# A change to a kernel

A Trainium2 kernel in raw Bass. Each change is traced through the code before it is run; then its result is given, and at the end why.

## The inputs

From the reference program:

~~~python
kernel_name = 'mk_dlrm_tower_d1_rec_r8_01dc1e'
~~~

The reference program's inputs, by name, type and shape:

~~~text
dense_ctx: float32 [1024, 16]
ids: int32 [1024, 32]
tbl_0: float32 [125000, 16]
tbl_1: float32 [1250, 16]
tbl_2: float32 [1000, 16]
tbl_3: float32 [125000, 16]
tbl_4: float32 [125000, 16]
tbl_5: float32 [1250, 16]
tbl_6: float32 [12500, 16]
tbl_7: float32 [1250, 16]
tbl_8: float32 [1000, 16]
tbl_9: float32 [1000, 16]
tbl_10: float32 [1250, 16]
tbl_11: float32 [125000, 16]
tbl_12: float32 [1250, 16]
tbl_13: float32 [12500, 16]
tbl_14: float32 [1250, 16]
tbl_15: float32 [1250, 16]
tbl_16: float32 [1000, 16]
tbl_17: float32 [1000, 16]
tbl_18: float32 [12500, 16]
tbl_19: float32 [125000, 16]
tbl_20: float32 [125000, 16]
tbl_21: float32 [1250, 16]
tbl_22: float32 [125000, 16]
tbl_23: float32 [125000, 16]
tbl_24: float32 [12500, 16]
tbl_25: float32 [125000, 16]
tbl_26: float32 [125000, 16]
tbl_27: float32 [125000, 16]
tbl_28: float32 [12500, 16]
tbl_29: float32 [125000, 16]
tbl_30: float32 [12500, 16]
tbl_31: float32 [1000, 16]
W_top1: float32 [272, 512]
b_top1: float32 [512]
W_top2: float32 [512, 256]
b_top2: float32 [256]
W_top3: float32 [256, 1]
L0_rec_W0: float32 [128, 1024]
L0_rec_b0: float32 [128]
L0_rec_W1: float32 [128, 2048]
L0_rec_b1: float32 [128]
L0_rec_W2: float32 [128, 2048]
L0_rec_b2: float32 [128]
~~~

## The kernel

This version passes the check below. Parts that the changes do not touch are left out, as marked.

~~~python
from contextlib import ExitStack
import concourse.bass as bass
from concourse import mybir
ALU = mybir.AluOpType
AXIS = mybir.AxisListType
ACT = mybir.ActivationFunctionType
F32 = mybir.dt.float32
F32R = mybir.dt.float32r
I32 = mybir.dt.int32
U32 = mybir.dt.uint32
P = 128
FIELDS = 32
EMBED = 16
HALF = 64
QUAD = 4
COLS = QUAD * P
TILES_PER_BLOCK = EMBED // QUAD
ITEM = 2
GROUP = 4
CHUNKS = FIELDS * HALF // P
GROUPS = CHUNKS // GROUP
ITEMS = CHUNKS // ITEM
XROWS = FIELDS + FIELDS // 2
# ... lines 24 to 26 left out
RUN = 8
WRAP = FIELDS - 2
BYTES = 4
TOP1, TOP2 = 512, 256
def number(t):
    return TILES_PER_BLOCK * t[0] + t[1]
def after(t, n):
    return (t[0], t[1] + n)
def uses_of_parity(t):
    return TILES_PER_BLOCK // 2 * t[0] + t[1] // 2 + 1
# ... lines 37 to 62 stand in the diff
def units_to(unit, layers=(1, 2, 3)):
# ... lines 64 to 74 stand in the diff
        self.steady = [len(of_kind(SLOT, kind)) for kind in (WHOLE, *SPLIT)]
        assert all(TILES_PER_BLOCK * n % ring == 0 for n, ring in zip(self.steady, RING))
    def items(self, s):
# ... lines 78 to 89 stand in the diff
            return self.before(kind, number(s)) + self.rank(s, item)
        return TILES_PER_BLOCK * self.steady[kind] * s[0] + self.before(kind, s[1]) + self.rank(s, item)
    def place(self, s, item, ring):
        kind = self.kind(s, item)
        if isinstance(s[0], int):
            return self.entry(s, item) % ring[kind]
        return (self.before(kind, s[1]) + self.rank(s, item)) % ring[kind]
def dlrm_tower(nc, dense_ctx, ids, tables, w_top1, b_top1, w_top2, b_top2, w_top3,
               w0, b0, w1, b1, w2, b2, xcols, out):
    batch = ids.shape[0]
    BLOCKS = batch // P
    TILES = BLOCKS * TILES_PER_BLOCK
    assert len(tables) == FIELDS
    plan = Plan(TILES)
    LAST0, LAST1, LAST2 = (0, GROUP // ITEM - 1), (1, ITEMS - 1), (2, ITEMS - 1)
    with ExitStack() as ctx:
        def sb(name, shape, dt=F32):
            return ctx.enter_context(nc.sbuf_tensor(name, shape, dt))
        def sb_at(name, shape, dt=F32):
            size = BYTES
            for n in shape[1:]:
                size *= n
            tensor = sb(name, shape, dt)
            return tensor, nc.sbuf_base - size
        def over(name, shape, dt, address):
            return nc.alloc_sbuf_tensor_at(name, shape, dt, offset=address)
        def ps(name, shape):
            return ctx.enter_context(nc.psum_tensor(name, shape, F32))
        def sem(name):
            return ctx.enter_context(nc.semaphore(name))
        w0T = sb("w0T", [P, GROUP, P])
        w0T_tail = sb("w0T_tail", [P, P], F32R)
        w1T = sb("w1T", [P, CHUNKS, P])
        w2T_high = sb("w2T_high", [P, CHUNKS, P], F32R)
        w2T_low = sb("w2T_low", [P, CHUNKS, P], F32R)
        wt3 = sb("wt3", [P, TOP2 // P])
        dense_parts = sb("dense_parts", [P, batch], F32R)
        wt_dense_parts = sb("wt_dense_parts", [P, TOP1], F32R)
        ident = sb("ident", [P, P])
        bias0 = sb("bias0", [P, 1])
        bias1 = sb("bias1", [P, 1])
        bias_kept = sb("bias_kept", [P, 1])
        bias_last = sb("bias_last", [P, 1])
        neg_last = sb("neg_last", [P, 1])
        last_tiles = sb("last_tiles", [P, 1])
        bt1 = sb("bt1", [P, TOP1 // P])
        bt2 = sb("bt2", [P, TOP2 // P])
        ids_sb = sb("ids_sb", [P, BLOCKS, FIELDS], I32)
        ids_now = sb("ids_now", [P, FIELDS], I32)
# ... lines 139 to 150 stand in the diff
                         for kind in SPLIT]
        unsplit, low = [None], [None]
        for kind in SPLIT:
            unsplit.append([])
            low.append([])
            for r in range(RING[kind]):
                raw, raw_at = sb_at(f"unsplit{kind}{r}", [P, ITEM, COLS])
                unsplit[kind].append(raw)
                low[kind].append(over(f"low{kind}{r}", [P, ITEM, COLS], F32R, raw_at))
        kept = [sb(f"kept{p}", [P, COLS]) for p in range(KEPT)]
        acc_kept = sb("acc_kept", [P, COLS])
        acc_last = sb("acc_last", [P, COLS])
# ... lines 163 to 169 stand in the diff
        wt1_low = over("wt1_low", WT, F32R, shifted_at)
        wt1_high = over("wt1_high", WT, F32R, shifted_at + 2 * TOP1 * BYTES)
        wt2 = over("wt2", WT, F32, emb_at)
        wt2_low = over("wt2_low", WT, F32R, emb_at)
        wt2_high = over("wt2_high", WT, F32R, four_times_at)
        hidden1 = over("hidden1", [P, 2 * TOP1 // P, TOP1], F32, spread_at[0])
        hidden1_low = over("hidden1_low", [P, 2 * TOP1 // P, TOP1], F32R, spread_at[0])
        hidden1_high = over("hidden1_high", [P, 2 * TOP1 // P, TOP1], F32R, spread_at[0] + 2 * TOP1 // P * TOP1 * BYTES)
        y0 = ps("y0", [P, COLS])
        y1 = ps("y1", [P, COLS])
        y2 = [ps(f"y2_{p}", [P, COLS]) for p in range(2)]
        h0 = ps("h0", [P, COLS])
        part = ps("part", [P, COLS])
        h1 = ps("h1", [P, COLS])
        xT = ps("xT", [P, COLS])
        prep = [bank[:, :].rearrange("p (a b) -> p a b", b=P) for bank in y2]
        s_ids = sem("s_ids")
        s_w0 = sem("s_w0")
        s_w1 = sem("s_w1")
        s_w2 = sem("s_w2")
        s_ordered = sem("s_ordered")
        s_dense = sem("s_dense")
        s_biases = sem("s_biases")
        s_wt1 = sem("s_wt1")
# ... lines 194 to 200 stand in the diff
        s_turned = sem("s_turned")
        s_stored = sem("s_stored")
        s_w_high = sem("s_w_high")
        s_tail_w = sem("s_tail_w")
        s_clear = sem("s_clear")
        s_denseT = sem("s_denseT")
# ... lines 207 to 215 left out
        s_xcols = sem("s_xcols")
# ... lines 217 to 219 left out
        s_first_rows = sem("s_first_rows")
# ... lines 221 to 225 left out
        s_low = [None] + [sem(f"s_low{kind}") for kind in SPLIT]
# ... lines 227 to 229 left out
        s_used = [sem(f"s_used{kind}") for kind in (WHOLE, *SPLIT)]
        s_tail = sem("s_tail")
        s_tail_high = sem("s_tail_high")
        s_tail_low = sem("s_tail_low")
        s_tail_used = sem("s_tail_used")
# ... lines 235 to 241 left out
        s_top_high = sem("s_top_high")
        s_top_low = sem("s_top_low")
# ... lines 244 to 249 left out
        w1_raw = flat(spread[0][:, 0:6, :])
        w2_raw = flat(spread[0][:, 6:12, :])
        w0_raw = flat(spread[0][:, 12:14, :])
        w0_wide = flat(spread[1][:, 9:13, :])
        w0_dist = flat(spread[0][:, 14:16, :])
        w_turned = [flat(prod[r][:, :, :]) for r in range(4)]
        dense_wide = flat(spread[1][:, 0:2, :]).rearrange("p (n c) -> p n c", c=P)
        wt_dense = spread[1][:, 2, :]
# ... lines 258 to 264 stand in the diff
                     (1, 1, 0): y1, (1, 1, 1): h0, (1, 1, 2): part, (1, 1, 3): h1,
                     (2, 0, 0): xT, (2, 0, 1): y0, (2, 1, 0): xT, (2, 1, 1): y0,
                     (3, 0, 0): y2[0], (3, 1, 0): y2[1]}
        PREP_GROUPS = 2 + 2 * GROUPS
        block = ctx.enter_context(nc.Block())
        @block.sync
        def _(sp):
            sp.dma_start(ids_sb[:, :, :], ids.rearrange("(n p) f -> p n f", p=P)).then_inc(s_ids, 16)
            sp.dma_start(w0_raw, w0[:, :]).then_inc(s_w0, 16)
            ALL, MORE = FIELDS * HALF, (CHUNKS + WRAP - FIELDS) * HALF
            for to, of in ((slice(0, ALL), slice(0, ALL)), (slice(ALL, ALL + MORE), slice(0, MORE))):
                sp.dma_start(w1_raw[0:HALF, to], w1[HALF:P, of]).then_inc(s_w1, 16)
                sp.dma_start(w1_raw[HALF:P, to], w1[0:HALF, of]).then_inc(s_w1, 16)
            for to, of in ((slice(0, ALL), slice(0, ALL)), (slice(ALL, ALL + MORE), slice(0, MORE))):
                sp.dma_start(w2_raw[:, to], w2[:, of]).then_inc(s_w2, 16)
            for to, of in ((bias0[HALF:P, :], b0[HALF:P]), (bias1[0:HALF, :], b1[HALF:P]),
                           (bias_kept[0:HALF, :], b0[0:HALF]), (bias_kept[HALF:P, :], b1[0:HALF]),
                           (bias_last[:, :], b2)):
                sp.dma_start(to, of.rearrange("(p a) -> p a", a=1)).then_inc(s_biases, 16)
            def store_x(t):
                sp.wait_ge(s_xrows, number(t) + 1)
                sp.dma_start(xcols[number(t)], xrows[:, :]).then_inc(s_xcols, 16)
            def load_shifted(t):
                x = xcols[number(t)]
                sp.wait_ge(s_xcols, 16 * (number(t) + 1))
                for j in range(GROUP):
                    sp.dma_start(shifted[FIELDS * j:FIELDS * (j + 1), :, :],
                                 bass.AP(x.tensor, x.offset + GROUP * j * COLS,
                                         [[COLS, FIELDS], [1, GROUP * COLS]])
                                 ).then_inc(s_shifted, 16)
                for j in range(GROUP):
                    sp.dma_start(shifted_tail[FIELDS * j:FIELDS * (j + 1), :],
                                 x[FIELDS // 2:XROWS, :]).then_inc(s_shifted_tail, 16)
            def load_spread(t, g):
                x = xcols[number(t)]
                k = t[1]
                if not (isinstance(t[0], int) and number(t) < 2):
                    item = (2, GROUP // ITEM * (g + 1) - 1)
                    sp.wait_ge(s_made[plan.kind(after(t, -1), item)], plan.entry(after(t, -1), item) + 1)
# ... lines 304 to 323 left out
            sp.wait_ge(s_xcols, 16)
# ... lines 325 to 329 left out
            sp.wait_ge(s_first, 2 * len(FIRST_ORDER))
            sp.wait_ge(s_xcols, 16 * 2)
# ... lines 332 to 339 left out
            with sp.Fori(0, BLOCKS - 1) as i:
                for k in range(START, START + TILES_PER_BLOCK):
                    load_factors((i, k + 1))
            load_factors((BLOCKS - 1, START + 1))
            load_spread((BLOCKS - 1, START + 1), GROUPS - 1)
            sp.wait_ge(s_made[WHOLE], plan.entry((BLOCKS - 1, TILES_PER_BLOCK - 2), LAST0) + 1)
            sp.dma_start(wt1[:, :].rearrange("p (c n) -> p c n", n=TOP1),
                         w_top1[0:2 * P, :].rearrange("(c p) n -> p c n", p=P)).then_inc(s_wt1, 16)
            sp.wait_ge(s_four, TILES)
            sp.dma_start(wt2[:, :].rearrange("p (c n) -> p c n", n=TOP2),
                         w_top2.rearrange("(c p) n -> p c n", p=P)).then_inc(s_wt2, 16)
            for n in range(2):
                sp.wait_ge(s_row, n + 1)
                sp.dma_start(out.rearrange("b a -> a b")[:, TOP1 * n:TOP1 * (n + 1)],
                             y_rows[n][0:1, :]).then_inc(s_out, 16)
            sp.wait_ge(s_out, 32)
        @block.gpsimd
        def _(pool):
            pool.memset(ident[:, :], 0.0).then_inc(s_ones, 1)
# ... lines 359 to 365 stand in the diff
                pool.wait_ge(s_now, b + 1)
                pool.sem_inc(s_block, 1)
            def begin(b):
                pool.wait_ge(s_looked, 16 * FIELDS * b)
                pool.wait_ge(s_emb, b)
                next_ids(b)
            def look_up(f):
                pool.indirect_dma_start(
                    out=looked_up[:, f, :], out_offset=None, in_=tables[f][:, :],
                    in_offset=bass.IndirectOffsetOnAxis(ap=ids_now[:, f:f + 1].bitcast(U32), axis=0),
                ).then_inc(s_looked, 16)
            def split_low(s, item):
                e, kind = plan.entry(s, item), BY_POOL
                pool.wait_ge(s_high[kind], e + 1)
# ... lines 380 to 396 stand in the diff
                            look_up(FIELDS // TILES_PER_BLOCK * quarter + left.pop(0))
# ... lines 398 to 405 stand in the diff
                for f in left:
                    look_up(FIELDS // TILES_PER_BLOCK * quarter + f)
            next_ids(0)
# ... lines 409 to 421 stand in the diff
            with pool.Fori(0, BLOCKS - 2) as i:
                for k in range(START, START + TILES_PER_BLOCK):
                    slot((i, k))
            for k in range(START, 2 * TILES_PER_BLOCK + 1):
                slot((BLOCKS - 2, k))
        @block.tensor
        def _(pe):
            def turn(n, chunks, rows, source):
                if n >= 2:
                    pe.wait_ge(s_stored, n - 1)
                for c in range(chunks):
                    last = pe.transpose(prep[n % 2][0:rows, c, :], source(c), ident[:, :])
                last.then_inc(s_turned, 1)
            def turn_dense():
                pe.wait_ge(s_dense, 16 * 2 * P // COPY)
                for b in range(BLOCKS):
                    last = pe.transpose((y0, y1)[b // GROUP][:, P * (b % GROUP):P * (b % GROUP + 1)], dense_wide[:, b, :],
                                        ident[:, :])
                last.then_inc(s_denseT, 1)
# ... lines 441 to 456 left out
            def turn_x(t):
                pe.wait_ge(s_four, number(t) + 1)
                if not (isinstance(t[0], int) and number(t) == 0):
                    pe.wait_ge(s_xrows, number(t))
                    pe.wait_ge(s_made[WHOLE], plan.entry(after(t, -2), LAST0) + 1)
                for e in range(QUAD):
                    last = pe.transpose(xT[:, P * e:P * (e + 1)],
                                        four_times[:, e, :, :].rearrange("p a f -> p (a f)"), ident[:, :])
                last.then_inc(s_xT, 1)
# ... lines 466 to 474 left out
            def multiply(s, item):
# ... lines 476 to 480 left out
                if kind == WHOLE:
                    z = prod[plan.place(s, item, RING)]
                    pe.wait_ge(s_made[kind], e + 1)
                    for c in range(ITEM):
                        w = (w0T, w1T)[layer][:, ITEM * n + c, :]
                        last = pe.matmul(y[:, :], w, z[:, c, :], start=(n == 0 and c == 0),
                                         stop=(item in (LAST0, LAST1) and c == ITEM - 1))
                    last.then_inc(s_used[kind], 1)
# ... lines 489 to 495 left out
            def multiply_low(s, item):
                layer, n = item
                if item == TAIL:
                    pe.wait_ge(s_tail_low, number(s) + 2)
                    pe.matmul(y0[:, :], w0T_tail[:, :], tail_parts[:, :], start=False, stop=False).then_inc(s_tail_used, 1)
# ... lines 501 to 503 left out
                pe.wait_ge(s_low[kind], plan.entry(s, item) + 1)
                for c in range(ITEM):
                    last = pe.matmul(accumulator(s, layer)[:, :], w2T_high[:, ITEM * n + c, :],
                                     z[:, c, :], start=False, stop=(item == LAST2 and c == ITEM - 1))
                last.then_inc(s_used[kind], 1)
            def slot(s, between={}):
                items = plan.items(s)
                nxt = after(s, 2)
                turn_after = (2, 4) if (2, 4) in items else TURN_AFTER.get(number(s))
                waiting = None
                for item in items:
                    if item != TAIL:
# ... lines 516 to 518 left out
                    waiting = item if item == TAIL or plan.kind(s, item) != WHOLE else None
                    if item in between:
                        first_unit(between[item])
                    if item == turn_after and (not isinstance(s[0], int) or number(nxt) < TILES):
                        if waiting and item == items[-1]:
# ... lines 524 to 530 left out
            def turn_rotated(t, n, c):
                pe.wait_ge(s_rotated, len(FIRST_ORDER) * t + n + 1)
                for e in range(QUAD):
                    last = pe.transpose(first_shifted[t][c][:, P * e:P * (e + 1)], rotated[t][c][:, P * e:P * (e + 1)],
                                        ident[:, :])
                last.then_inc(s_first, 1)
            for n, c in enumerate(FIRST_ORDER):
# ... lines 538 to 544 stand in the diff
            with pe.Fori(0, BLOCKS - 1) as i:
                for k in range(START, START + TILES_PER_BLOCK):
                    slot((i, k))
            def three_passes(y, w_high, w_low, z_high, z_low, start=False, stop=False):
                pe.matmul(y, w_high, z_high, start=start, stop=False)
                pe.matmul(y, w_low, z_high, start=False, stop=False)
                return pe.matmul(y, w_high, z_low, start=False, stop=stop)
            def top1(unit, col):
                _, n, m = unit
                rows = slice(TOP1 * n, TOP1 * (n + 1))
                cols = slice(TOP1 * col + P * m, TOP1 * col + P * (m + 1))
                return three_passes(unit_bank[unit][:, :], wt1_high[:, cols], wt1_low[:, cols],
                                    z_high[n][col][:, :], z_low[col][:, rows], stop=(col == 1))
            def top1_dense(unit):
                _, n, m = unit
                pe.matmul(unit_bank[unit][:, :], wt_dense_parts[:, P * m:P * (m + 1)],
                          dense_parts[:, TOP1 * n:TOP1 * (n + 1)], start=True, stop=False)
            def top2(unit):
                _, n, m = unit
                pe.wait_ge(s_hidden_low, TOP1 // P * (n + 1))
# ... lines 565 to 567 left out
                for c in range(TOP1 // P):
                    cols = slice(TOP2 * c + P * m, TOP2 * c + P * (m + 1))
                    of = TOP1 // P * n + c
                    last = three_passes(unit_bank[unit][:, :], wt2_high[:, cols], wt2_low[:, cols],
                                        hidden1_high[:, of, :], hidden1_low[:, of, :],
                                        start=(c == 0), stop=(c == TOP1 // P - 1))
                last.then_inc(s_top, 1)
            def top3(unit):
                _, n, _ = unit
                pe.wait_ge(s_relu, units_to((2, n, 1), (1, 2)))
                pe.wait_ge(s_sum2, TILES - 1 + n + 1)
                for c in range(TOP2 // P):
                    last = pe.matmul(unit_bank[unit][0:1, :], wt3[:, c:c + 1], prod[2 * n + c][:, 0, :],
                                     start=(c == 0), stop=(c == TOP2 // P - 1))
                last.then_inc(s_top, 1)
            def first_unit(unit):
                if unit == (1, 0, 0):
                    pe.wait_ge(s_top_high, 3)
                    pe.wait_ge(s_top_low, 3)
                    pe.wait_ge(s_kept1, TILES)
# ... lines 588 to 594 left out
            pe.wait_ge(s_made[plan.kind((BLOCKS - 1, TILES_PER_BLOCK), LAST2)],
# ... lines 596 to 614 left out
        def _(act):
            TOP_HIGH_AFTER = {(TILES - 1, (2, 2)): (0, 1), (TILES - 1, (2, 3)): (2,), (TILES - 1, (2, 4)): (3,),
                              (TILES, (2, 4)): (4,)}
            RELU_AFTER = {(TILES, (2, 3)): (1, 0, 0), (TILES, (2, 5)): (1, 0, 1), (TILES, (2, 7)): (1, 0, 2)}
            for r, (raw, s_w, landed) in enumerate(((w1_raw, s_w1, 64), (w1_raw, s_w1, 64), (w2_raw, s_w2, 32), (w2_raw, s_w2, 32))):
                act.wait_ge(s_w, landed)
                for half in range(2):
                    first = (2 * GROUP * (r % 2) + CHUNKS * half) * HALF
                    last = act.copy(w_turned[r].rearrange("p (c h i j) -> p h c i j", h=2, i=HALF // RUN, j=RUN)[:, half],
                                    bass.AP(raw.tensor, raw.offset + first,
# ... lines 625 to 631 stand in the diff
            act.wait_ge(s_dense, 16 * 2 * P // COPY)
            act.copy(wt_dense_parts[:, :], wt_dense).then_inc(s_dense_high, 1)
            def take_rows(t):
                b = t[0] + t[1] // TILES_PER_BLOCK
                act.wait_ge(s_looked, 16 * FIELDS * (b + 1))
                act.copy(emb[:, :, :], looked_up[:, :, :]).then_inc(s_emb, 1)
            def repeat_fields(t):
                q = t[1] % TILES_PER_BLOCK
                act.wait_ge(s_emb, t[0] + t[1] // TILES_PER_BLOCK + 1)
                act.wait_ge(s_xT, number(t))
                act.copy(four_times[:, :, :, :],
                         emb[:, :, QUAD * q:QUAD * (q + 1)].rearrange("p f e -> p e f").unsqueeze(2).to_broadcast(
                             [P, QUAD, GROUP, FIELDS])).then_inc(s_four, 1)
            def take_x(t):
                act.wait_ge(s_xT, number(t) + 1)
                act.wait_ge(s_xcols, 16 * number(t))
                act.copy(xrows[:, :], xT[0:XROWS, :]).then_inc(s_xrows, 1)
            def go_on(h, y, half, bias, s_h):
                lanes = slice(half * HALF, half * HALF + HALF)
                for to in (slice(0, HALF), slice(HALF, P)):
                    last = act.activation(h[to, :], y[lanes, :], ACT.Relu, bias=bias[lanes, :])
                last.then_inc(s_h, 1)
            def keep(t, y, half, s_kept):
                lanes = slice(half * HALF, half * HALF + HALF)
                act.activation(kept[t[1] % KEPT][lanes, :], y[lanes, :], ACT.Relu,
                               bias=bias_kept[lanes, :]).then_inc(s_kept, 1)
            def split_high(s, item):
                e, kind = plan.entry(s, item), plan.kind(s, item)
# ... lines 660 to 670 stand in the diff
                    act.wait_ge(s_made[WHOLE], plan.entry(s, LAST1) + 1)
                go_on(h0, y0, 1, bias0, s_h0)
                if not isinstance(s[0], int) or number(s) >= 2:
                    act.wait_ge(s_sum_kept, number(s) - 1)
                keep(after(s, 1), y0, 0, s_kept0)
            def slot(s):
                items = plan.items(s)
                nxt = after(s, 2)
                more = not isinstance(s[0], int) or number(nxt) < TILES
# ... lines 680 to 697 stand in the diff
                            top_high(part)
                    if isinstance(s[0], int) and (number(s), item) in RELU_AFTER:
                        if item == (2, 3):
                            act.wait_ge(s_top_b, 3 * 16)
                        relu(RELU_AFTER[number(s), item])
                    if more and item == x_after:
                        take_x(nxt)
                    if item == h0_after and LAST0 in items:
                        next_h0(s)
                    if more and item == ready_after:
                        if nxt[1] % TILES_PER_BLOCK == 0:
                            take_rows(nxt)
                        repeat_fields(nxt)
                if more and x_after is None and LAST1 in items:
                    take_x(nxt)
                if h0_after is None and LAST0 in items:
                    next_h0(s)
                if more and x_after is None and LAST1 not in items:
                    take_x(nxt)
                if LAST1 in items:
                    act.wait_ge(s_used[WHOLE], plan.entry(s, LAST1) + 1)
                    if LAST2 in items:
                        act.wait_ge(s_made[plan.kind(s, LAST2)], plan.entry(s, LAST2) + 1)
                    go_on(h1, y1, 0, bias1, s_h1)
# ... lines 722 to 727 stand in the diff
                    copy = act.copy(z_high[0][col][:, :], (z_kept, z_last)[col][:, 0:TOP1])
                elif part == 2:
                    act.wait_ge(s_wt1, 16)
                    copy = act.copy(wt1_high[:, :], wt1[:, :])
                elif part == 3:
                    act.wait_ge(s_wt2, 16)
                    act.wait_ge(s_xT, TILES)
                    act.wait_ge(s_xcols, 16 * TILES)
                    copy = act.copy(wt2_high[:, :], wt2[:, :])
                else:
                    act.wait_ge(s_z, 2 * BLOCKS + col)
                    copy = act.copy(z_high[1][col][:, :], (z_kept, z_last)[col][:, TOP1:2 * TOP1])
                copy.then_inc(s_top_high, 1)
            def relu(unit):
# ... lines 742 to 744 left out
                if layer == 1:
                    of = TOP1 // P * n + m
# ... lines 747 to 753 left out
            def take_first(t):
                for n, c in enumerate(FIRST_ORDER):
                    act.wait_ge(s_first, len(FIRST_ORDER) * t + n + 1)
                    act.copy(shifted_tail[:, :] if c == GROUP else shifted[:, c, :], first_shifted[t][c][:, :]).then_inc(
# ... lines 758 to 760 left out
            act.wait_ge(s_tail, 1)
            act.wait_ge(s_made[WHOLE], GROUP // ITEM)
# ... lines 763 to 776 left out
        def _(dve):
# ... lines 778 to 807 left out
            def dense_low():
# ... lines 809 to 814 left out
                dve.tensor_tensor(wt_dense_parts[HALF:P, :], wt_dense[HALF:P, :], wt_dense_parts[HALF:P, :].bitcast(F32),
                                  ALU.subtract).then_inc(s_dense_parts, 1)
            for n, home in enumerate(homes):
# ... lines 818 to 821 left out
                if n == 1:
                    dve.tensor_copy(home, source).then_inc(s_tail_w, 1)
                    dve.wait_ge(s_tail_w, 1)
                    for quarter in (1, 3):
                        lanes = slice(FIELDS * quarter, FIELDS * (quarter + 1))
                        last = dve.tensor_tensor(w0T_tail[lanes, :], source[lanes, :],
                                                 w0T_tail[lanes, :].bitcast(F32), ALU.subtract)
                    last.then_inc(s_stored, 1)
                elif n in lows:
                    dve.tensor_copy(home, source).then_inc(s_w_high, 1)
                    dve.wait_ge(s_w_high, sorted(lows).index(n) + 1)
                    dve.tensor_tensor(lows[n], source, home.bitcast(F32), ALU.subtract).then_inc(s_stored, 1)
# ... lines 834 to 836 left out
            dve.tensor_scalar(neg_last[:, :], bias_last[:, :], -1.0, None, ALU.mult).then_inc(s_neg, 1)
            dve.tensor_scalar(last_tiles[:, :], bias_last[:, :], float(TILES_PER_BLOCK), None, ALU.mult).then_inc(s_neg, 1)
# ... lines 839 to 842 left out
            def rotate(t):
                unwrapped_rows = unwrapped[t].rearrange("p (e w) -> p e w", w=XROWS)
                for to, fields in ((slice(0, FIELDS), FIELDS), (slice(FIELDS, XROWS), XROWS - FIELDS)):
                    dve.tensor_copy(unwrapped_rows[:, :, to], emb[:, 0:fields, QUAD * t:QUAD * (t + 1)].rearrange(
                        "p f e -> p e f")).then_inc(s_unwrapped, 1)
                dve.wait_ge(s_unwrapped, 2 * (t + 1))
                for c in FIRST_ORDER:
                    dve.tensor_copy(rotated[t][c].rearrange("p (e a f) -> p e a f", a=GROUP, f=FIELDS),
                                    bass.AP(unwrapped[t].tensor, unwrapped[t].offset + (c if c < GROUP else FIELDS // 2),
                                            [list(unwrapped[t].ap[0]), [XROWS, QUAD],
                                             [GROUP if c < GROUP else 0, GROUP], [1, FIELDS]])).then_inc(s_rotated, 1)
            def multiply(s, item):
                layer, n = item
                t = after(s, {0: 1, 1: 0, 2: -1}[layer])
                if isinstance(s[0], int) and number(s) < 1 and layer == 0:
                    dve.wait_ge(s_first_rows, len(FIRST_ORDER) * number(t) + {TAIL: 1, (0, 0): 3, (0, 1): 5}[item])
                elif item == (0, 0):
                    dve.wait_ge(s_shifted, 16 * GROUP * (number(t) - 1))
                if item == (0, 0):
                    dve.wait_ge(s_xT, number(t) + 1)
# ... lines 863 to 870 stand in the diff
                if layer == 1:
                    if n == 0:
                        dve.wait_ge(s_h0, number(t) + 1)
                    if n % (GROUP // ITEM) == 0:
                        dve.wait_ge(s_spread[t[1] % 2][n // (GROUP // ITEM)], 16 * uses_of_parity(t))
                if item == (2, 0):
                    dve.wait_ge(s_h1, number(t) + 1)
                e, kind = plan.entry(s, item), plan.kind(s, item)
                if not isinstance(e, int) or e >= RING[kind]:
                    dve.wait_ge(s_used[kind], e - RING[kind] + 1)
                r = plan.place(s, item, RING)
# ... lines 882 to 901 stand in the diff
                e, kind = plan.entry(s, item), BY_DVE
                dve.wait_ge(s_high[kind], e + 1)
                r = plan.place(s, item, RING)
                dve.tensor_tensor(low[kind][r][:, :, :], unsplit[kind][r][:, :, :],
                                  high[kind][r][:, :, :].bitcast(F32), ALU.subtract).then_inc(s_low[kind], 1)
            def first_of_block(t, col):
                if t[1] % TILES_PER_BLOCK:
                    return False
                b = t[0] + t[1] // TILES_PER_BLOCK
                if not isinstance(b, int) or b > 0:
                    dve.wait_ge(s_z, 2 * b + col)
                return True
            def add_kept(t):
                dve.wait_ge(s_kept0, number(t) + 1)
                dve.wait_ge(s_kept1, number(t) + 1)
                z = kept[t[1] % KEPT]
# ... lines 918 to 922 left out
            def add_last(t):
                dve.wait_ge(s_used[plan.kind(after(t, 1), LAST2)], plan.entry(after(t, 1), LAST2) + 1)
                y = y2[t[1] % 2]
# ... lines 926 to 936 left out
            def fold_kept(t):
                if t[1] % TILES_PER_BLOCK == TILES_PER_BLOCK - 1:
                    dve.wait_ge(s_sum_kept, number(t) + 1)
                    fold(acc_kept, z_kept, t)
            def fold_last(t):
                if t[1] % TILES_PER_BLOCK == TILES_PER_BLOCK - 1:
                    dve.wait_ge(s_sum2, number(t) + 1 + 1)
                    fold(acc_last, z_last, t)
            TOP_LOW_AFTER = {(TILES - 1, (2, 4)): (0, 1), (TILES - 1, (2, 5)): (2,), (TILES - 1, (2, 6)): (3,),
                             (TILES, (2, 5)): (4,)}
            HIDDEN_AFTER = {(TILES, (2, 4)): (1, 0, 0), (TILES, (2, 6)): (1, 0, 1), (TILES, (2, 7)): (1, 0, 2)}
            def top_low(part):
                dve.wait_ge(s_top_high, part + 1)
                n, col = part // 4, part % 2
                if part in (2, 3):
                    low, raw, high = ((wt1_low, wt1, wt1_high), (wt2_low, wt2, wt2_high))[part - 2]
                    dve.tensor_tensor(low[:, :], raw[:, :], high[:, :].bitcast(F32), ALU.subtract).then_inc(s_top_low, 1)
                else:
                    rows = slice(TOP1 * n, TOP1 * (n + 1))
                    dve.tensor_tensor(z_low[col][:, rows], (z_kept, z_last)[col][:, rows],
                                      z_high[n][col][:, :].bitcast(F32), ALU.subtract).then_inc(s_top_low, 1)
            def hidden_low(unit):
                _, n, m = unit
                dve.wait_ge(s_relu, units_to(unit, (1, 2)))
                of = TOP1 // P * n + m
                dve.tensor_tensor(hidden1_low[:, of, :], hidden1[:, of, :], hidden1_high[:, of, :].bitcast(F32),
                                  ALU.subtract).then_inc(s_hidden_low, 1)
# ... lines 964 to 983 stand in the diff
                    if s[1] >= START and item == ADD_KEPT_AFTER:
                        add_kept(after(s, -2))
                    if s[1] >= START and item == FOLD_KEPT_AFTER:
                        fold_kept(after(s, -2))
                    if plan.is_last(s) and item == (2, 0):
                        add_kept(after(s, -2))
# ... lines 990 to 996 stand in the diff
                            top_low(part)
                    if isinstance(s[0], int) and (number(s), item) in HIDDEN_AFTER:
                        hidden_low(HIDDEN_AFTER[number(s), item])
                    if item == (2, 4) and s[1] >= START:
                        fold_last(after(s, -2))
# ... lines 1002 to 1007 left out
            for k in range(START):
                slot((0, k))
            with dve.Fori(0, BLOCKS - 1) as i:
                for k in range(START, START + TILES_PER_BLOCK):
                    slot((i, k))
            for k in range(START, TILES_PER_BLOCK + 1):
                slot((BLOCKS - 1, k))
            add_last((BLOCKS - 1, TILES_PER_BLOCK - 1))
            fold_last((BLOCKS - 1, TILES_PER_BLOCK - 1))
            top_low(5)
            hidden_low((1, 0, 3))
            for m in range(TOP1 // P):
# ... lines 1020 to 1024 left out
def kernel(**inputs):
# ... lines 1026 to 1035 left out
    tiles = batch // P * TILES_PER_BLOCK
# ... lines 1037 to 1044 left out
~~~

## The check

Each version is built for the chip and then run in the instruction-level simulator with its race detector on. The run must end, and the outputs must be finite and agree with the reference within bounds. A version can fail by a data race, a semaphore race, a deadlock, NaN or inf, wrong values, a read of memory that it has not written, or a refusal by the build. The simulator fills memory that was never written with NaN and refuses most reads of bytes that still belong to an earlier tile.

## Change 1, to the kernel above

~~~diff
--- before.py
+++ after.py
@@ -37,26 +37,31 @@
 TAIL = (0, -1)
 SLOT = [(1, 0), (1, 1), (2, 0), (1, 2), (2, 1), (1, 3), (0, 0), (2, 2), TAIL, (1, 4), (0, 1),
         (2, 3), (1, 5), (2, 4), (1, 6), (2, 5), (1, 7), (2, 6), (2, 7)]
-MADE = SLOT[:-4] + [(2, 6), (2, 5), (1, 7), (2, 7)]
+MAKE_A, LOW_A, MAKE_B, LOW_B = range(4)
+TAIL_LOW = TAIL + (LOW_A,)
+MADE = [(1, 0), (1, 1), (2, 0), (1, 2), (2, 1), (1, 3), (0, 0), (2, 2), TAIL, (1, 4), (0, 1), TAIL_LOW,
+        (2, 3), (1, 5), (2, 4), (1, 6), (2, 6, MAKE_A), (2, 5), (2, 6, LOW_A), (1, 7), (2, 6, MAKE_B), (2, 7),
+        (2, 6, LOW_B)]
 EARLY = {-1: [TAIL, (0, 0), (0, 1)],
          0: [(1, 0), (1, 1), (0, 0), (1, 2), TAIL, (1, 3), (0, 1), (1, 4), (1, 5), (1, 6), (1, 7)]}
+EARLY_MADE = {-1: [TAIL, (0, 0), TAIL_LOW, (0, 1)],
+              0: [(1, 0), (1, 1), (0, 0), (1, 2), TAIL, (1, 3), TAIL_LOW, (0, 1), (1, 4), (1, 5), (1, 6), (1, 7)]}
 TURN_AFTER = {-1: (0, 1), 0: (1, 4)}
 START = 2
 WHOLE, BY_POOL, BY_DVE = range(3)
 SPLIT = (BY_POOL, BY_DVE)
 RING = (4, 4, 2)
-IN_PARTS = (2, 6)
+IN_PARTS = [(2, 6)]
 LAST_BY_DVE = [(2, 2), (2, 5), (2, 7)]
 ADD_KEPT_AFTER = (1, 1)
 KEPT = 4
 FOLD_KEPT_AFTER = (2, 2)
 LOOKUPS_AFTER = ((0, 0, 2, 0, 0, 3, 3), (0, 0, 1, 1, 1, 2, 2))
 LOOKUPS_FIRST = (0, 1)
-LOOKUPS_BEFORE_TAIL = 4
-def kind_of(item, last):
+def kind_of(item, last, early=False):
     if item[0] < 2:
         return WHOLE
-    return BY_DVE if item in (LAST_BY_DVE if last else [IN_PARTS]) else BY_POOL
+    return BY_DVE if item in (LAST_BY_DVE if last else IN_PARTS) else BY_POOL
 FIRST_UNITS = {(2, 1): (1, 0, 0), (2, 3): (1, 0, 1), (2, 5): (1, 0, 2), (2, 7): (1, 0, 3)}
 UNITS = [(1, 0, 0), (1, 0, 1), (1, 0, 2), (1, 0, 3), (2, 0, 0), (1, 1, 0), (1, 1, 1), (1, 1, 2), (1, 1, 3),
          (2, 0, 1), (2, 1, 0), (3, 0, 0), (2, 1, 1), (3, 1, 0)]
@@ -64,11 +69,11 @@
     return len([u for u in UNITS[:UNITS.index(unit) + 1] if u[0] in layers])
 def slot_items(n, tiles):
     tile = {0: n + 1, 1: n, 2: n - 1}
+    if n == tiles:
+        return [(2, m) for m in range(ITEMS)]
     return [x for x in EARLY.get(n, SLOT) if 0 <= tile[x[0]] < tiles]
-def made_items(items):
-    return [x for x in MADE if x in items] if IN_PARTS in items and (1, 7) in items else items
-def of_kind(items, kind, last=False):
-    return [x for x in items if x != TAIL and kind_of(x, last) == kind]
+def of_kind(items, kind, last=False, early=False):
+    return [x for x in items if x != TAIL and kind_of(x, last, early) == kind]
 class Plan:
     def __init__(self, tiles):
         self.tiles = tiles
@@ -78,12 +83,21 @@
         return slot_items(number(s), self.tiles) if isinstance(s[0], int) else SLOT
     def is_last(self, s):
         return isinstance(s[0], int) and number(s) == self.tiles
+    def is_early(self, s):
+        return isinstance(s[0], int) and number(s) < 1
+    def steps(self, s):
+        if self.is_last(s):
+            return self.items(s)
+        made = EARLY_MADE[number(s)] if self.is_early(s) else MADE
+        return [x for x in made if x[:2] in self.items(s)]
+    def in_parts(self, s, item):
+        return item in IN_PARTS and not self.is_last(s)
     def kind(self, s, item):
-        return kind_of(item, self.is_last(s))
+        return kind_of(item, self.is_last(s), self.is_early(s))
     def before(self, kind, n):
-        return sum(len(of_kind(slot_items(m, self.tiles), kind)) for m in range(-1, n))
+        return sum(len(of_kind(slot_items(m, self.tiles), kind, False, m < 1)) for m in range(-1, n))
     def rank(self, s, item):
-        return of_kind(self.items(s), self.kind(s, item), self.is_last(s)).index(item)
+        return of_kind(self.items(s), self.kind(s, item), self.is_last(s), self.is_early(s)).index(item)
     def entry(self, s, item):
         kind = self.kind(s, item)
         if isinstance(s[0], int):
@@ -139,12 +153,11 @@
         emb, emb_at = sb_at("emb", [P, FIELDS, EMBED])
         looked_up = sb("looked_up", [P, FIELDS, EMBED])
         four_times, four_times_at = sb_at("four_times", [P, QUAD, GROUP, FIELDS])
-        xrows = sb("xrows", [XROWS, COLS])
+        xrows, xrows_at = sb_at("xrows", [XROWS, COLS])
         shifted, shifted_at = sb_at("shifted", [P, GROUP, COLS])
         shifted_tail, shifted_tail_at = sb_at("shifted_tail", [P, COLS])
         spread, spread_at = zip(*[sb_at(f"spread{p}", [P, CHUNKS, COLS]) for p in range(2)])
         prod = [sb(f"prod{r}", [P, ITEM, COLS]) for r in range(RING[WHOLE])]
-        tail, tail_at = sb_at("tail", [P, COLS])
         tail_high, tail_high_at = sb_at("tail_high", [P, COLS], F32R)
         tail_parts, tail_parts_at = sb_at("tail_parts", [P, COLS], F32R)
         high = [None] + [[sb(f"high{kind}{r}", [P, ITEM, COLS], F32R) for r in range(RING[kind])]
@@ -163,7 +176,7 @@
         z_kept, z_kept_at = sb_at("z_kept", [P, batch])
         z_last, z_last_at = sb_at("z_last", [P, batch])
         z_low = [over("z_kept_low", [P, batch], F32R, z_kept_at), over("z_last_low", [P, batch], F32R, z_last_at)]
-        z_high = [[over("z_high00", [P, TOP1], F32R, tail_at), over("z_high01", [P, TOP1], F32R, tail_high_at)],
+        z_high = [[over("z_high00", [P, TOP1], F32R, xrows_at), over("z_high01", [P, TOP1], F32R, tail_high_at)],
                   [over("z_high10", [P, TOP1], F32R, tail_parts_at), over("z_high11", [P, TOP1], F32R, shifted_tail_at)]]
         WT = [P, 2 * TOP1]
         wt1 = over("wt1", WT, F32, shifted_at)
@@ -194,7 +207,6 @@
         s_wt2 = sem("s_wt2")
         s_top_b = sem("s_top_b")
         s_ones = sem("s_ones")
-        s_zero = sem("s_zero")
         s_ident = sem("s_ident")
         s_neg = sem("s_neg")
         s_sym = sem("s_sym")
@@ -258,7 +270,7 @@
         FIRST_AT = (3, 9)
         unwrapped = [flat(spread[1][:, n:n + 1, :])[:, 0:QUAD * XROWS] for n in FIRST_AT]
         rotated = [[spread[1][:, n + 1 + c, :] for c in range(GROUP + 1)] for n in FIRST_AT]
-        first_shifted = [[y1, y2[0], y2[1], h1, part], [y2[1], h1, part, y2[0], y2[0]]]
+        first_shifted = [[y1, y2[0], y2[1], h1, part], [y2[1], h1, y2[0], y2[1], part]]
         FIRST_ORDER = [GROUP, 0, 1, 2, 3]
         y_rows = [acc_kept, acc_last]
         unit_bank = {(1, 0, 0): y0, (1, 0, 1): y1, (1, 0, 2): h0, (1, 0, 3): part,
@@ -359,7 +371,6 @@
             pool.wait_ge(s_ones, 1)
             pool.affine_select(out=ident[:, :], in_=ident[:, :], compare_op=ALU.not_equal, fill=1.0,
                                base=0, pattern=[[-1, P]], channel_multiplier=1).then_inc(s_ident, 1)
-            pool.memset(tail_high[:, :].bitcast(F32), 0.0).then_inc(s_zero, 1)
             pool.wait_ge(s_ids, 16)
             def next_ids(b):
                 pool.tensor_copy(ids_now[:, :], ids_sb[:, bass.ds(b, 1), :]).then_inc(s_now, 1)
@@ -380,17 +391,12 @@
                 r = plan.place(s, item, RING)
                 pool.tensor_tensor(low[kind][r][:, :, :], unsplit[kind][r][:, :, :],
                                    high[kind][r][:, :, :].bitcast(F32), ALU.subtract).then_inc(s_low[kind], 1)
-            def split_tail(s):
-                pool.wait_ge(s_tail_high, number(s) + 2)
-                pool.wait_ge(s_tail_used, number(s) + 1)
-                pool.tensor_tensor(tail_parts[:, :], tail[:, :], tail_high[:, :].bitcast(F32),
-                                   ALU.subtract).then_inc(s_tail_low, 1)
             def slot(s):
                 quarter = (s[1] + 2) % TILES_PER_BLOCK
                 b = s[0] + (s[1] + 2) // TILES_PER_BLOCK + 1
                 left = list(range(FIELDS // TILES_PER_BLOCK)) if not isinstance(b, int) or b < BLOCKS else []
                 items = plan.items(s)
-                mine = of_kind(items, BY_POOL, plan.is_last(s))
+                mine = of_kind(items, BY_POOL, plan.is_last(s), plan.is_early(s))
                 def look_up_some(count):
                     for _ in range(count):
                         if left:
@@ -398,8 +404,6 @@
                 look_up_some(LOOKUPS_FIRST[quarter > 0])
                 for n, item in enumerate(mine):
                     split_low(s, item)
-                    if TAIL in items and item == (2, 2):
-                        split_tail(s)
                     if item == (2, 2) and left and quarter == 0:
                         begin(b)
                     look_up_some(LOOKUPS_AFTER[quarter > 0][n])
@@ -409,13 +413,7 @@
             for f in range(FIELDS):
                 look_up(f)
             begin(1)
-            for f in range(LOOKUPS_BEFORE_TAIL):
-                look_up(f)
-            split_tail((0, -1))
-            for f in range(LOOKUPS_BEFORE_TAIL, 3 * LOOKUPS_BEFORE_TAIL):
-                look_up(f)
-            split_tail((0, 0))
-            for f in range(3 * LOOKUPS_BEFORE_TAIL, 3 * FIELDS // TILES_PER_BLOCK):
+            for f in range(3 * FIELDS // TILES_PER_BLOCK):
                 look_up(f)
             for k in range(1, START):
                 slot((0, k))
@@ -538,7 +536,7 @@
                 turn_rotated(0, n, c)
             slot((0, -1))
             for n, c in enumerate(FIRST_ORDER):
-                pe.wait_ge(s_first_rows, len(FIRST_ORDER) + (1 if c == 3 else 0))
+                pe.wait_ge(s_first_rows, len(FIRST_ORDER) + (2 if c == 3 else 0))
                 turn_rotated(1, n, c)
             for k in range(START):
                 slot((0, k))
@@ -625,7 +623,6 @@
                                             [list(raw.ap[0]), [HALF, 2 * GROUP], [2 * HALF + RUN, HALF // RUN], [1, RUN]]))
                 last.then_inc(s_ordered, 1)
             act.wait_ge(s_biases, 5 * 16)
-            act.wait_ge(s_zero, 1)
             act.wait_ge(s_denseT, 1)
             for n, bank in enumerate((y0, y1)):
                 act.copy(dense_parts[:, TOP1 * n:TOP1 * (n + 1)], bank[:, :])
@@ -660,11 +657,16 @@
                 act.wait_ge(s_made[kind], e + 1)
                 r = plan.place(s, item, RING)
                 act.copy(high[kind][r][:, :, :], unsplit[kind][r][:, :, :]).then_inc(s_high[kind], 1)
-            def part_high(s, c):
-                e = plan.entry(s, IN_PARTS)
+            def part_high(s, item, c):
+                e = plan.entry(s, item)
                 act.wait_ge((s_part, s_made[BY_DVE])[c], e + 1)
-                to = high[BY_DVE][plan.place(s, IN_PARTS, RING)]
+                to = high[BY_DVE][plan.place(s, item, RING)]
                 act.copy(to[:, c, :], part[:, :]).then_inc((s_part_high, s_high[BY_DVE])[c], 1)
+            def tail_highs(s):
+                act.wait_ge(s_tail, number(s) + 2)
+                act.wait_ge(s_tail_used, number(s) + 1)
+                act.copy(tail_parts[0:HALF, :], part[0:HALF, :])
+                act.copy(tail_high[HALF:P, :], part[HALF:P, :]).then_inc(s_tail_high, 1)
             def next_h0(s):
                 act.wait_ge(s_used[WHOLE], plan.entry(s, LAST0) + 1)
                 if LAST1 in plan.items(s):
@@ -680,18 +682,16 @@
                 ready_after = (2, 2) if (2, 2) in items else (0, 0)
                 h0_after = (1, 7) if (2, 4) in items else None
                 x_after = (2, 5) if (2, 5) in items else None
-                last_slot = plan.is_last(s)
-                for item in made_items(items):
-                    if item == TAIL:
-                        act.wait_ge(s_tail, number(s) + 2)
-                        act.wait_ge(s_tail_low, number(s) + 1)
-                        act.copy(tail[0:HALF, :].bitcast(F32R), tail[0:HALF, :])
-                        act.copy(tail_high[HALF:P, :], tail[HALF:P, :]).then_inc(s_tail_high, 1)
-                    elif item == IN_PARTS and not last_slot:
-                        part_high(s, 0)
+                for step in plan.steps(s):
+                    item = step[:2]
+                    if step == TAIL:
+                        tail_highs(s)
+                    elif len(step) == 3:
+                        if step[2] in (MAKE_A, MAKE_B):
+                            part_high(s, item, step[2] // 2)
+                        if step[2] != MAKE_B:
+                            continue
                     elif plan.kind(s, item) != WHOLE:
-                        if item == LAST2 and not last_slot:
-                            part_high(s, 1)
                         split_high(s, item)
                     if isinstance(s[0], int) and (number(s), item) in TOP_HIGH_AFTER:
                         for part in TOP_HIGH_AFTER[number(s), item]:
@@ -722,6 +722,8 @@
                     keep(s, y1, 1, s_kept1)
             def top_high(part):
                 n, col = part // 4, part % 4 % 2
+                if part == 0:
+                    act.wait_ge(s_xcols, 16 * TILES)
                 if part in (0, 1, 4):
                     act.wait_ge(s_tail_used, TILES)
                 if part in (0, 1):
@@ -863,8 +865,8 @@
                 if item == TAIL:
                     if not isinstance(t[0], int) or number(t) > 1:
                         dve.wait_ge(s_shifted_tail, 16 * GROUP * (number(t) - 1))
-                    dve.wait_ge(s_tail_low, number(t))
-                    dve.tensor_tensor(tail[:, :], shifted_tail[:, :], xT[:, :], ALU.mult).then_inc(s_tail, 1)
+                    part_free(s, item)
+                    dve.tensor_tensor(part[:, :], shifted_tail[:, :], xT[:, :], ALU.mult).then_inc(s_tail, 1)
                     return
                 x = shifted if layer == 0 else spread[t[1] % 2]
                 b = (xT, h0, h1)[layer]
@@ -882,20 +884,35 @@
                 z = prod[r][:, :, :] if kind == WHOLE else unsplit[kind][r][:, :, :]
                 dve.tensor_tensor(z, x[:, ITEM * n:ITEM * (n + 1), :],
                                   b[:, :].unsqueeze(1).to_broadcast([P, ITEM, COLS]), ALU.mult).then_inc(s_made[kind], 1)
-            def make_part(s, c):
-                e = plan.entry(s, IN_PARTS)
-                if c == 0 and (not isinstance(e, int) or e >= RING[BY_DVE]):
-                    dve.wait_ge(s_used[BY_DVE], e - RING[BY_DVE] + 1)
-                if c == 1:
+            def part_free(s, item):
+                before = IN_PARTS.index(item) if item != TAIL else 0
+                if before:
+                    dve.wait_ge(s_low[BY_DVE], plan.entry(s, IN_PARTS[before - 1]) + 1)
+                elif item != TAIL and TAIL in plan.items(s):
+                    dve.wait_ge(s_tail_low, number(s) + 2)
+                elif not isinstance(s[0], int) or number(s) >= START:
+                    dve.wait_ge(s_low[BY_DVE], plan.entry(after(s, -1), IN_PARTS[-1]) + 1)
+                elif number(s) == 0:
+                    dve.wait_ge(s_tail_low, 1)
+            def make_part(s, item, c):
+                e = plan.entry(s, item)
+                if c == 0:
+                    if not isinstance(e, int) or e >= RING[BY_DVE]:
+                        dve.wait_ge(s_used[BY_DVE], e - RING[BY_DVE] + 1)
+                    part_free(s, item)
+                else:
                     dve.wait_ge(s_part_low, e + 1)
-                elif not isinstance(e, int) or e >= 1:
-                    dve.wait_ge(s_low[BY_DVE], e)
-                dve.tensor_tensor(part[:, :], spread[(s[1] - 1) % 2][:, ITEM * IN_PARTS[1] + c, :], h1[:, :],
+                dve.tensor_tensor(part[:, :], spread[(s[1] - 1) % 2][:, ITEM * item[1] + c, :], h1[:, :],
                                   ALU.mult).then_inc((s_part, s_made[BY_DVE])[c], 1)
-            def part_low(s, c):
-                e = plan.entry(s, IN_PARTS)
+            def part_low(s, item, c):
+                if item == TAIL:
+                    dve.wait_ge(s_tail_high, number(s) + 2)
+                    dve.tensor_tensor(tail_parts[HALF:P, :], part[HALF:P, :], tail_high[HALF:P, :].bitcast(F32),
+                                      ALU.subtract).then_inc(s_tail_low, 1)
+                    return
+                e = plan.entry(s, item)
                 dve.wait_ge((s_part_high, s_high[BY_DVE])[c], e + 1)
-                r = plan.place(s, IN_PARTS, RING)
+                r = plan.place(s, item, RING)
                 dve.tensor_tensor(low[BY_DVE][r][:, c, :], part[:, :], high[BY_DVE][r][:, c, :].bitcast(F32),
                                   ALU.subtract).then_inc((s_part_low, s_low[BY_DVE])[c], 1)
             def split_low(s, item):
@@ -964,20 +981,17 @@
             def slot(s):
                 waiting = None
                 items = plan.items(s)
-                in_parts = IN_PARTS in items and not plan.is_last(s)
-                for item in made_items(items):
-                    whole_item = not (in_parts and item == IN_PARTS)
-                    mine = item != TAIL and whole_item and plan.kind(s, item) == BY_DVE
-                    if whole_item:
+                for step in plan.steps(s):
+                    item = step[:2]
+                    mine = item != TAIL and len(step) == 2 and plan.kind(s, item) == BY_DVE
+                    if len(step) == 2:
                         multiply(s, item)
+                    elif step[2] in (LOW_A, LOW_B):
+                        part_low(s, item, step[2] // 2)
                     else:
-                        make_part(s, 0)
-                    if in_parts and item == (2, 5):
-                        part_low(s, 0)
-                    if in_parts and item == LAST1:
-                        make_part(s, 1)
-                    if in_parts and item == LAST2:
-                        part_low(s, 1)
+                        make_part(s, item, step[2] // 2)
+                    if len(step) == 3 and step[2] != MAKE_B:
+                        continue
                     if waiting:
                         split_low(s, waiting)
                     waiting = item if mine else None
@@ -990,7 +1004,7 @@
                     if plan.is_last(s) and item == (2, 3):
                         add_kept(after(s, -1))
                         fold_kept(after(s, -1))
-                    if item == (2, 3) and s[1] >= START:
+                    if item == ((1, 5) if (1, 5) in items else (2, 3)) and s[1] >= START:
                         add_last(after(s, -2))
                     if isinstance(s[0], int) and (number(s), item) in TOP_LOW_AFTER:
                         for part in TOP_LOW_AFTER[number(s), item]:
~~~

### Trace

1. Hunks in order.
- Constants: MADE gains three-element steps (MAKE_A=0, LOW_A=1, MAKE_B=2, LOW_B=3), plus `TAIL_LOW`, `EARLY_MADE`; `IN_PARTS` becomes a list.
- Plan: `steps`, `is_early`, `in_parts`; slot TILES returns (2,0)..(2,7).
- Memory: `tail` goes; `z_high00` moves onto `xrows`.
- Semaphores: `s_zero` goes. Banks: `first_shifted[1]` is reassigned.
- Pool: memset of `tail_high` and `split_tail` go.
- PE: the c==3 wait rises from 6 to 7.
- ACT: the `s_zero` wait goes; `part_high` takes an item; `tail_highs` is new; `slot` walks steps; `top_high(0)` waits on `s_xcols`.
- DVE: the tail product goes to bank `part`; `part_free` is new; `part_low` handles TAIL; `add_last` moves after (1,5).

2. Plan arithmetic. `kind_of` ignores `early`, so `entry` and `rank` keep their values. Filtering SLOT to layer 2 gives (2,0)..(2,7) already, so slot TILES is unchanged. Slot 0 has no layer 2; slot TILES-1 has no layer 0, and `x[:2] in self.items(s)` drops both TAIL and TAIL_LOW there. The `//2` of steps 0,1,2,3 gives 0,0,1,1, the right halves. The local name `part` in the `slot` loops does not reach `multiply`, `part_high`, `tail_highs` or `part_free`, which are separate functions.

3. The (2,6) steps. Old DVE order: make 0, multiply (2,5), low 0, multiply (1,7), make 1, multiply (2,7), low 1. The new list gives the same order. Hooks for item (2,6) run once, at MAKE_B, since the other three continue. `top_low(3)` at (TILES-1,(2,6)) waits `s_top_high` >= 4, produced on ACT after (2,4), earlier than either half. No cycle.

4. Who supplies `tail_high[0:HALF]` now that the memset is gone? The old subtraction read all 128 lanes; the new one reads `tail_high[HALF:P, :]`, which `tail_highs` writes just before. PE skips TAIL in the first pass (`if item != TAIL`), and `multiply_low` reads only `w0T_tail` and `tail_parts`. `tail_parts[0:HALF]` comes from ACT and `[HALF:P]` from DVE, so all lanes are written. Values match: the old lower half was the rounded product minus zero.

5. Legality. The tail multiply has one PSUM input (`xT`), one SBUF input and an fp32 PSUM output. The subtraction has one PSUM and one SBUF input, both starting at lane 64. The Trainium skill's PSUM page permits one tensor input from PSUM and 4-byte writes. GpSimd no longer touches the tail, which it could not read in PSUM.

6. One tail in order. DVE writes `part`, `s_tail` = n+2. ACT waits that and `s_tail_used` >= n+1 (PE finished the previous `tail_parts`), copies both halves and sets `s_tail_high` = n+2. DVE waits it, subtracts, `s_tail_low` = n+2. PE waits `s_tail_low` >= n+2. The first ACT copy has no increment; the second follows it on ACT, which the PSUM page calls strict FIFO. DVE's write of `tail_parts[HALF:P]` is ordered after PE's previous read through ACT's wait. Accesses of bank `part` by the two engines do not overlap.

7. Is `part` free at each TAIL?
- Slot -1: PE put tile 0's tail rows there; DVE waits `s_first_rows` >= 1, which is ACT's copy out.
- Slot 0: DVE waits `s_tail_low` >= 1 and `s_first_rows` >= 6.
- Slot 1: `part_free` issues nothing, because 1 < START and 1 != 0. Does the write pass slot 0's subtraction unordered? Before it, (1,0) waits `s_h0` >= 2. That comes from `next_h0` of slot 0, after `s_used` of (0,1). PE reaches (0,1) only after the tail's low matmul, which follows (1,3) and waits `s_tail_low` >= 2. The chain orders it.
- Slot 2: `entry(after(s,-1),(2,6))+1` names slot 1's `s_low[BY_DVE]`; DVE itself made that increment earlier. Middle slots do the same.

8. Is `part` free at MAKE_A? With TAIL present, DVE waits `s_tail_low` >= n+2, incremented at TAIL_LOW earlier in the slot. Slot 1 asks for 3 and gets it. At TILES-1 it waits for the previous slot's (2,6). Both are already issued.

9. PE's first turns. For tile 1 the order is c=4 `part`, 0 `y2[1]`, 1 `h1`, 2 `y2[0]`, 3 `y2[1]`. The write to `part` comes after PE's slot -1, which waited `s_tail_low` >= 1, so slot -1's readers are done. The wait `s_first_rows` >= 5 frees tile 0's banks. c=3 reuses the bank of c=0, whose copy is row count 7 (tail is 6), matching 5 + 2. ACT's startup order is left out at places, but the old code also needed `s_tail_high` from ACT's slot -1 before PE could reach these turns.

10. New coupling: DVE blocks in TAIL_LOW on ACT. ACT's tail stands behind its (2,2) hook. `repeat_fields(n+2)` needs `s_xT` >= n+2, given by the turn in slot n-1. `take_rows` needs look-ups issued by Pool by the end of slot n-1, whose splits rest on ACT's slot n-1. Neither needs DVE past TAIL. DVE makes (1,4) and (0,1) before TAIL_LOW; (0,1) needs the ring of 4, thus the use of (1,2), already consumed by PE ahead of TAIL. PE waits for the tail low only with (1,4) available. In slot -1, TAIL_LOW comes after (0,0), and ACT's tail is its first step. No cycle is found.

11. `z_high00` on `xrows`. `size` for [48,512] is 2048 bytes per partition, equal to [128,512] fp32; the shorter tensor still reserves its bytes on all partitions. `s_xcols` >= 16*TILES proves the last store read `xrows`; its source copy ran in slot TILES-3 and the wait is at TILES-1, so it is satisfied. `z_high01` over `tail_high` is behind `s_tail_used` >= TILES, itself behind DVE's last read.

12. Pool look-ups: 4 + 8 + 12 = 24 before, `3*32//4` = 24 now, after the same `begin(1)`. `s_zero` loses both its increment and its wait.

13. `add_last` after (1,5): MADE has (2,3), (1,5), (2,4), so it still precedes `fold_last` at (2,4). Slot TILES has no (1,5) and uses (2,3). The `y2` bank is needed again only in slot n+1. That closes.

14. Nothing traced fails. The riskiest access is slot 1's tail write to `part` with no wait of its own; DVE's `dve.wait_ge(s_h0, number(t) + 1)`, through PE's `pe.wait_ge(s_tail_low, number(s) + 2)`, closes it. The remaining risk is in the omitted startup and PE lines. The forecast is a pass.

Verdict before the run: it passes the check (chance of passing: 83 in 100).

### Result

The version failed with a data race.

~~~text
RaceCondition: Single-core race (core 0)
WRITE(wt2_high_66) without proper synchronization with prior op READ(z_high00_57) which is DVE instruction #841, but this WRITE is only synchronized with DVE instructions through #840.
Prior Instruction I-3474 : DVE TensorTensor wait:S[s_top_high]>=1 out=[dt.float32r@z_kept_low_55_set:[[1024, 128], [1, 512]]] in=[dt.float32@z_kept_set:[[1024, 128], [1, 512]], dt.float32@z_high00_57_set:[[512, 128], [1, 512]]] op=AluOpType.subtract  update:S[s_top_low]++1
[cut]
~~~

## Trying a fix

The message says `wt2_high` is written while DVE instruction #841, `top_low(0)`'s read of `z_high00`, is ordered only through #840; a part of it is cut. `four_times` takes 4*4*32*4 = 2048 bytes, and `xrows` follows it. `wt2_high` starts at `four_times_at` and takes 2*512*4 = 4096 bytes, so its second half is `xrows`, where the change put `z_high00`. Step 11 compared only sizes. `top_high(3)` does not wait for that read, and PE needs `z_high00` even later, so a wait there alone would lose operand data. One repair is to give `z_high00` 2048 bytes that stay free. `w0T` has them: layer 0 ends in slot TILES-2, where ACT's `next_h0` waits for `s_used` of LAST0. This needs no new buffer.

~~~diff
--- before.py
+++ after.py
@@ -132,5 +132,5 @@
         def sem(name):
             return ctx.enter_context(nc.semaphore(name))
-        w0T = sb("w0T", [P, GROUP, P])
+        w0T, w0T_at = sb_at("w0T", [P, GROUP, P])
         w0T_tail = sb("w0T_tail", [P, P], F32R)
         w1T = sb("w1T", [P, CHUNKS, P])
@@ -154,5 +154,5 @@
         looked_up = sb("looked_up", [P, FIELDS, EMBED])
         four_times, four_times_at = sb_at("four_times", [P, QUAD, GROUP, FIELDS])
-        xrows, xrows_at = sb_at("xrows", [XROWS, COLS])
+        xrows = sb("xrows", [XROWS, COLS])
         shifted, shifted_at = sb_at("shifted", [P, GROUP, COLS])
         shifted_tail, shifted_tail_at = sb_at("shifted_tail", [P, COLS])
@@ -177,5 +177,5 @@
         z_last, z_last_at = sb_at("z_last", [P, batch])
         z_low = [over("z_kept_low", [P, batch], F32R, z_kept_at), over("z_last_low", [P, batch], F32R, z_last_at)]
-        z_high = [[over("z_high00", [P, TOP1], F32R, xrows_at), over("z_high01", [P, TOP1], F32R, tail_high_at)],
+        z_high = [[over("z_high00", [P, TOP1], F32R, w0T_at), over("z_high01", [P, TOP1], F32R, tail_high_at)],
                   [over("z_high10", [P, TOP1], F32R, tail_parts_at), over("z_high11", [P, TOP1], F32R, shifted_tail_at)]]
         WT = [P, 2 * TOP1]
@@ -723,6 +723,4 @@
             def top_high(part):
                 n, col = part // 4, part % 4 % 2
-                if part == 0:
-                    act.wait_ge(s_xcols, 16 * TILES)
                 if part in (0, 1, 4):
                     act.wait_ge(s_tail_used, TILES)
~~~

`z_high00` now fills exactly the 2048 bytes of `w0T`, which no other printed overlay covers. ACT writes it in slot TILES-1, after its wait in slot TILES-2 for PE's last layer 0 product, so the old weights are dead. `top_high(3)` keeps its own `s_xcols` wait for `xrows`. The space total does not grow. The remaining risk is a left-out late reader of `w0T` or a second fault in the tail's use of bank `part`; both look small. Chance of passing: 87 in 100.

The patched version passed the check.

The pass confirms that `z_high00` over `w0T` removes the race; the patched version was not run on a chip. It cures the fault and keeps the change's saving of `tail`. The removed wait in part 0 guarded only `xrows`; no run tested that hunk alone. "Step 11 compared only sizes" is false: it also checked that "the last store read `xrows`". A separate 2048-byte buffer would also serve, at the cost of that saving.

## Why change 1 failed

An overlay occupies its own size from its address, whatever tensor gave that address, and bytes that two overlays share must not be live in both together. The rule comes from the code's address arithmetic. Before the change `z_high00` lay over `tail`, outside that range.

A chip would be harmed: two tensors share live bytes. PE also reads `z_high[n][col]` in `top1`, and before unit (1, 0, 0) it waits `s_kept1` >= TILES, which ACT reaches only at the end of slot TILES-1, after part 3. Wrong sums are expected (not run).

The trace in hindsight. Step 11 went wrong. It counted the bytes of `xrows` and checked its former users, but assumed that `xrows` had no other overlay, and never added up the one that starts next door.

A printed clue stood in part 3 of `top_high`: before `act.copy(wt2_high[:, :], wt2[:, :])` the code waits `act.wait_ge(s_xcols, 16 * TILES)`, which makes sense only if that copy overwrites `xrows`. Comparing the `TOP_HIGH_AFTER` and `TOP_LOW_AFTER` entries for (2,4) would then have shown the race.

Step 14's "Nothing traced fails" and its choice of riskiest access fall with step 11. Steps 7 and 8, on when bank `part` is free, hold.

To carry over. When a change places an alias on an existing buffer, compute the byte range of every other overlay that starts before the new alias ends, including those larger than the tensor they are named after, and compare lifetimes, not only those of the buffer's former users.
